# A change to a kernel

A Trainium2 kernel in raw Bass. Each change is traced through the code before it is run; then its result is given, and at the end why.

## The inputs

From the reference program:

~~~python
kernel_name = 'mk_xattn_ffn_d1_seqx_r4_a95ef8'
~~~

The reference program's inputs, by name, type and shape:

~~~text
x: float32 [8, 256, 512]
ctx_512: float32 [8, 256, 128]
L0_ffn_gate_w: float32 [512, 8]
L0_ffn_w_gate: float32 [8, 512, 352]
L0_ffn_w_up: float32 [8, 512, 352]
L0_ffn_w_down: float32 [8, 352, 512]
L0_ffn_sw_gate: float32 [512, 704]
L0_ffn_sw_up: float32 [512, 704]
L0_ffn_sw_down: float32 [704, 512]
~~~

## The kernel

This version passes the check below. Parts that the changes do not touch are left out, as marked.

~~~python
from contextlib import ExitStack
import concourse.bass as bass
from concourse import mybir
P = 128
F32 = mybir.dt.float32
F32R = mybir.dt.float32r
BF16 = mybir.dt.bfloat16
I32 = mybir.dt.int32
U32 = mybir.dt.uint32
ALU = mybir.AluOpType
ACT = mybir.ActivationFunctionType
AX_X = mybir.AxisListType.X
B, S, E = 8, 256, 512
KV, G, D = 8, 4, 16
H = KV * G
T = B * S
NT = T // P
ST = S // P
EC = E // P
HALF = KV // 2
# ... lines 21 to 24 left out
NE, TOP, HID = 8, 2, 352
SETS = 2
# ... lines 27 to 29 left out
W_COLS = DOWN_AT + HC * E
PIECES = 4
SLOT_TILES = (TOP * T) // P + NE - 1
LOOP_TILES = 4
# ... lines 34 to 40 stand in the diff
Q_RUNS = ((0, 3, 0, 1), (0, 2, 3, 1), (0, 1, 5, 1))
K_RUNS = ((0, 1, 0, 3), (1, 1, 3, 2), (2, 1, 5, 1))
ROWS = TERMS * D
ROWS_MAX = ROWS + 2
def rsqrt_newton(eng, chain, out, variance, v, t):
    chain(eng.tensor_scalar(v, variance, EPS, None, ALU.add))
    chain(eng.tensor_scalar(out.bitcast(I32), v.bitcast(I32), -0.5, RSQRT_SEED, ALU.mult, ALU.add))
    chain(eng.tensor_scalar(v, v, -0.5, None, ALU.mult))
    for _ in range(NEWTON):
        chain(eng.tensor_tensor(t, out, out, ALU.mult))
        chain(eng.tensor_tensor(t, t, v, ALU.mult))
        chain(eng.scalar_tensor_tensor(out=out, in0=t, scalar=1.5, in1=out, op0=ALU.add, op1=ALU.mult))
# ... lines 53 to 74 left out
    for s, job, away in JOBS:
# ... lines 76 to 86 left out
def attention(nc, x_res, ident, ident_bf, ln2, x, ctx512, q_scr, k_scr, xg, sh, sl, shared_src):
    mean2, rstd2 = ln2
    x_dram = x.rearrange("b (t p) e -> b p t e", p=P)
    ctx_dram = ctx512.rearrange("b (t p) e -> b p t e", p=P)
    with ExitStack() as ctx:
        def sb(name, shape, dt=F32):
            return ctx.enter_context(nc.sbuf_tensor(name, shape, dt))
        def psum(name, shape, dt=F32):
            return ctx.enter_context(nc.psum_tensor(name, shape, dt))
        def sem(name):
            return ctx.enter_context(nc.semaphore(name))
        stats = sb("stats", [P, NT, 6])
        mean_var = sb("mean_var", [P, NT, 2])
        rstd = sb("rstd", [P, NT])
        var = sb("var", [P, NT])
        newton = sb("newton", [P, NT])
# ... lines 103 to 134 left out
        ln_step = sem("ln_step")
# ... lines 136 to 162 left out
        block = ctx.enter_context(nc.Block())
# ... lines 164 to 355 left out
        def _(dve):
            done = [0]
            def chain(ins):
                done[0] += 1
                ins.then_inc(ln_step, 1)
                dve.wait_ge(ln_step, done[0])
            def statistics(t0, t1):
# ... lines 363 to 375 stand in the diff
                t = ST * b + st
                nc.vector.tensor_scalar(xn[:, st], x_res[:, bass.ds(t, 1), :].rearrange("p o c -> p (o c)"), mean_var[:, bass.ds(t, 1), 0],
                                        rstd[:, bass.ds(t, 1)], ALU.subtract, ALU.mult).then_inc(xn_ready[st], 1)
            def query_rest(b, n, st):
# ... lines 380 to 382 left out
                nc.vector.tensor_tensor(q_rest[:], job_bank(f"query_{st}", n).rearrange("p (c s) -> p c s", s=P), q_part[:, n % 2, :, 0, st * P:(st + 1) * P],
                                        ALU.subtract).then_inc(job_read[f"query_{st}"], 1)
# ... lines 385 to 437 left out
            for b in range(2):
# ... lines 439 to 444 left out
                for st in range(ST):
# ... lines 446 to 449 left out
                    if b == 0:
# ... lines 451 to 454 left out
                        nc.vector.tensor_tensor(low, q_rest[:], middle, ALU.subtract).then_inc(q_split, 1)
            key_rest(1, 1)
            for k in range(KV):
                for st in range(ST):
                    take_max(0, 0, k, st)
                if k == HALF - 1:
                    split_max(0, 0, 0)
# ... lines 462 to 502 stand in the diff
                if job.startswith("out"):
                    half, st = job_index(job)
# ... lines 505 to 507 left out
            def do_job(name, b, n):
                if not name.startswith(("max", "out")):
                    bank = job_bank(name, n)
                if name.startswith("query"):
                    st = int(name[-1])
                    pe.wait_ge(xn_ready[st], b + 1)
                    for c in range(EC):
                        last = nc.tensor.transpose(bank[:, c * P:(c + 1) * P], xn[:, st, c * P:(c + 1) * P], ident[:])
# ... lines 516 to 608 left out
class Splitter:
    def __init__(self, nc, pool, stage, high_loaded, stage_loaded, split):
        self.nc, self.pool, self.stage = nc, pool, stage
        self.high_loaded, self.stage_loaded, self.split = high_loaded, stage_loaded, split
    @staticmethod
    def part(buffer, piece):
        col, rows, chunks, width, _ = piece
        return buffer[0:rows, col:col + chunks * width].rearrange("p (c j) -> p c j", j=width)
    def staged(self, k, piece):
        _, rows, chunks, width, _ = piece
# ... lines 619 to 623 left out
    def subtract(self, k, piece, high, low):
        self.pool.wait_ge(self.high_loaded[k % PIECES], 16 * (k // PIECES) + 16)
        self.pool.wait_ge(self.stage_loaded[k % 2], 16 * (k // 2) + 16)
# ... lines 627 to 633 stand in the diff
            return ctx.enter_context(nc.sbuf_tensor(name, shape, dt))
        def psum(name, shape, dt=F32):
            return ctx.enter_context(nc.psum_tensor(name, shape, dt))
        def sem(name):
            return ctx.enter_context(nc.semaphore(name))
        GT = 4
        xn = sb("xn2", [P, 2, E])
# ... lines 641 to 689 stand in the diff
                act.wait_ge(turned, t + 1)
                nc.scalar.activation(xt[:, (nt // GT) % 2, :, (nt % GT) * P:(nt % GT + 1) * P], ps_t[:, nt % 2].rearrange("p (c s) -> p c s", s=P),
                                     ACT.Copy).then_inc(copied, 1)
            for t in range(NT):
                copy_tile(t, t)
                if t % GT == GT - 1:
                    g = t // GT
# ... lines 697 to 703 stand in the diff
            def project(g):
                pe.wait_ge(copied, GT * g + GT)
                if g >= 1:
                    pe.wait_ge(lt_ready, g)
                for c in range(EC):
                    last = nc.tensor.matmul(ps_l[:], gw[:, c], xt[:, g % 2, c], start=(c == 0), stop=(c == EC - 1))
                last.then_inc(projected, 1)
            def turn_back(g):
                pe.wait_ge(lt_ready, g + 1)
                for j in range(GT):
                    last = nc.tensor.transpose(ps_r[:, GT * g + j], lt[:, g % 2, j * P:(j + 1) * P], ident[0:NE, 0:NE])
                last.then_inc(back, 1)
            for t in range(NT):
                pe.wait_ge(xn_ready, t + 1)
                if t >= 2:
                    pe.wait_ge(copied, t - 1)
                for c in range(EC):
                    last = nc.tensor.transpose(ps_t[:, t % 2, c * P:(c + 1) * P], xn[:, t % 2, c * P:(c + 1) * P], ident[:])
                last.then_inc(turned, 1)
                if t % GT == 1 and t > GT:
                    turn_back(t // GT - 1)
                if t % GT == 0 and t >= GT:
# ... lines 726 to 735 stand in the diff
            def chain(ins):
                done[0] += 1
                ins.then_inc(step, 1)
                dve.wait_ge(step, done[0])
            for t in range(NT):
                if t >= 2:
                    dve.wait_ge(turned, t - 1)
# ... lines 743 to 805 stand in the diff
    units = SETS * t_n
    r_n = SLOT_TILES if routed else 0
    tag = "a" if routed else "b"
    with ExitStack() as ctx:
        def sb(name, shape, dt=F32):
            return ctx.enter_context(nc.sbuf_tensor(name + tag, shape, dt))
        def psum(name, shape, dt=F32):
            return ctx.enter_context(nc.psum_tensor(name + tag, shape, dt))
        def sem(name):
            return ctx.enter_context(nc.semaphore(name + tag))
        x_in = sb("x_in", [P, 2 if routed else 1, E])
# ... lines 817 to 820 left out
        if routed:
            w_high, w_low = sb("w_high", [P, 2, W_COLS], F32R), sb("w_low", [P, 2, W_COLS], F32R)
            stage = sb("stage", [P, 2, UP_AT])
            to_sort = sb("to_sort", [P, 2, E])
            token = sb("token", [P, 1])
            y_out = to_sort
# ... lines 827 to 832 stand in the diff
        x_turned, x_high_ready, x_split = sem("x_turned"), sem("x_high_ready"), sem("x_split")
        up_done, silu_done, hidden_ready = sem("up_done"), sem("silu_done"), sem("hidden_ready")
        h_turned, h_high_ready, h_split = sem("h_turned"), sem("h_high_ready"), sem("h_split")
# ... lines 836 to 841 stand in the diff
        else:
            y_loaded = [sem(f"y_loaded{i}") for i in range(2)]
            part_ready, result_ready, stored = sem("part_ready"), sem("result_ready"), [sem(f"stored{i}") for i in range(2)]
        block = ctx.enter_context(nc.Block())
        @block.sync
        def _(sp):
            if routed:
                for par in range(2):
                    sp.wait_ge(sorted_[par], 16 * TOP * NT // 2)
# ... lines 851 to 869 left out
            else:
# ... lines 871 to 873 left out
                with sp.Fori(0, t_n) as m:
                    store(2 * m, 0, m)
                    store(2 * m + 1, 1, m + t_first)
                for par in range(2):
                    sp.wait_ge(stored[par], 16 * t_n)
        @block.gpsimd
        def _(pool):
            nc.gpsimd.memset(hidden[:, HID:], 0.0).then_inc(pad_set, 1)
            if routed:
# ... lines 883 to 906 stand in the diff
                    for k in some:
                        splitter.subtract(k, pieces[k], w_high[:, e % 2], w_low[:, e % 2])
                        if k + 2 < NE * PIECES:
                            splitter.load_stage(k + 2, pieces[k + 2])
            else:
                def gather(k, nk, par, t):
                    if nk >= 2:
                        pool.wait_ge(result_ready, k - 1)
                    for j in range(TOP):
                        pool.indirect_dma_start(out=y_in[:, par, j], out_offset=None, in_=y[:, :],
                                                in_offset=bass.IndirectOffsetOnAxis(ap=slots[:, j, t:t + 1], axis=0)).then_inc(y_loaded[par], 16)
# ... lines 918 to 923 left out
        def _(act):
            def x_part(a):
                act.wait_ge(x_turned, a + 1)
                nc.scalar.activation(x_high[:], ps_x[:], ACT.Copy).then_inc(x_high_ready, 1)
            def silu(q):
                act.wait_ge(up_done, q + 1)
                nc.scalar.activation(gated[:], ps_g[:, 0:HID], ACT.Silu).then_inc(silu_done, 1)
            def h_part(q):
                act.wait_ge(h_turned, q + 1)
                nc.scalar.activation(h_high[:], ps_h[:], ACT.Copy).then_inc(h_high_ready, 1)
            def shared_tile(m, last):
                silu(2 * m)
                h_part(2 * m)
                silu(2 * m + 1)
                if not last:
                    x_part(m + 1)
                h_part(2 * m + 1)
            x_part(0)
            with act.Fori(0, t_n - 1) as m:
                shared_tile(m, False)
            shared_tile(t_n - 1, not routed)
            if routed:
                with act.Fori(0, r_n - 1) as i:
                    silu(units + i)
                    x_part(t_n + i + 1)
                    h_part(units + i)
                silu(units + r_n - 1)
                h_part(units + r_n - 1)
        @block.vector
        def _(dve):
            def normalize(out_ap, t):
# ... lines 955 to 963 stand in the diff
            def hide(q):
                dve.wait_ge(silu_done, q + 1)
                nc.vector.tensor_tensor(hidden[:, 0:HID], ps_u[:, 0:HID], gated[:], ALU.mult).then_inc(hidden_ready, 1)
# ... lines 967 to 977 stand in the diff
                dve.wait_ge(down_done, 2 * m + 2)
                row = x_res[:, bass.ds(m + t_first, 1), :].rearrange("p o c -> p (o c)")
                nc.vector.tensor_tensor(row, row, ps_y[:], ALU.add).then_inc(y_read, 1)
            def combine(k, nk, par, m, t):
                if routed:
                    return
                dve.wait_ge(y_loaded[par], 32 * m + 32)
                if nk >= 2:
                    dve.wait_ge(stored[par], 16 * m)
                row = x_res[:, bass.ds(t, 1), :].rearrange("p o c -> p (o c)")
                nc.vector.scalar_tensor_tensor(out=result[:, par], in0=y_in[:, par, 0], scalar=weights_out[:, bass.ds(t, 1), 0], in1=row,
                                               op0=ALU.mult, op1=ALU.add).then_inc(part_ready, 1)
                dve.wait_ge(part_ready, k + 1)
                nc.vector.scalar_tensor_tensor(out=result[:, par], in0=y_in[:, par, 1], scalar=weights_out[:, bass.ds(t, 1), 1], in1=result[:, par],
                                               op0=ALU.mult, op1=ALU.add).then_inc(result_ready, 1)
# ... lines 993 to 1023 stand in the diff
                    shared_tile(m, 2)
            shared_tile(t_n - 1, t_n - 1)
            if routed:
                def copy_y(i, ni):
                    dve.wait_ge(down_done, units + i + 1)
                    if ni >= 2:
                        dve.wait_ge(y_stored[ni % 2], 8 * (i - ni % 2))
                    else:
                        dve.wait_ge(sorted_[ni], 16 * TOP * NT // 2)
# ... lines 1033 to 1051 left out
            else:
                add_shared(t_n - 1)
                dve.wait_ge(y_read, t_n)
# ... lines 1055 to 1065 stand in the diff
                if nq >= 1:
                    pe.wait_ge(hidden_ready, q)
                for bank, at in ((ps_g, 0), (ps_u, UP_AT)):
                    for c in range(EC):
                        cols = slice(at + c * HID, at + (c + 1) * HID)
                        for k, (x_part, w_part) in enumerate(((x_high, high), (x_high, low), (x_low, high))):
                            last = nc.tensor.matmul(bank[:, 0:HID], x_part[:, c], w_part(P, cols), start=(c == 0 and k == 0),
                                                    stop=(c == EC - 1 and k == 2))
                last.then_inc(up_done, 1)
            def turn_h(q, nq):
# ... lines 1076 to 1078 left out
                for c in range(HC):
                    last = nc.tensor.transpose(ps_h[:, c], hidden[:, c * P:(c + 1) * P], ident[:])
                last.then_inc(h_turned, 1)
            def down(q, high, low, first, final):
                pe.wait_ge(h_split, q + 1)
                for c in range(HC):
                    rows = P if c < HC - 1 else HID_TAIL
                    cols = slice(DOWN_AT + c * E, DOWN_AT + (c + 1) * E)
                    for k, (h_part, w_part) in enumerate(((h_high, high), (h_high, low), (h_low, high))):
                        last = nc.tensor.matmul(ps_y[:], h_part[0:rows, c], w_part(rows, cols), start=(first and c == 0 and k == 0),
                                                stop=(final and c == HC - 1 and k == 2))
                last.then_inc(down_done, 1)
            def shared(s):
# ... lines 1092 to 1107 stand in the diff
                    pe.wait_ge(y_read, m)
                down(2 * m, *shared(0), True, False)
# ... lines 1110 to 1119 stand in the diff
                return
            def planned(i):
                _, (expert, slot) = nc.values_load_multi_w_load_instructions(plan[0:1, bass.ds(i, 1), :].rearrange("p o k -> p (o k)"),
                                                                           engines=[mybir.EngineType.PE], min_val=0, max_val=NE)
# ... lines 1124 to 1136 left out
            def routed_step(i, ni):
                if ni >= 1:
                    last_tile = planned(i - 1)
                turn_routed(i + 1, ni + 1)
                if ni >= 1:
                    routed_down(i - 1, last_tile)
                else:
                    down(units - 1, *shared(1), False, True)
# ... lines 1145 to 1150 stand in the diff
            with pe.Fori(1, 1 + loops, LOOP_TILES) as i:
                for k in range(LOOP_TILES):
# ... lines 1153 to 1159 left out
def build(nc, x, ctx512, gate_w, w_gate, w_up, w_down, sw_gate, sw_up, sw_down, out):
    q_scr = nc.dram_tensor("q_scr", (B, E, TERMS, S), BF16, kind="Internal").ap()
    k_scr = nc.dram_tensor("k_scr", (B, KV * D, TERMS, S), BF16, kind="Internal").ap()
    xg = nc.dram_tensor("x_sorted", (SLOT_ROWS, E), F32, kind="Internal").ap()
    y = nc.dram_tensor("y_sorted", (SLOT_TILES * P, E), F32, kind="Internal").ap()
    with ExitStack() as ctx:
        def sb(name, shape, dt=F32):
            return ctx.enter_context(nc.sbuf_tensor(name, shape, dt))
        x_res = sb("x_res", [P, NT, E])
        ident = sb("ident", [P, P])
        ident_bf = sb("ident_bf", [P, P], BF16)
        mean2, rstd2 = sb("mean2", [P, NT]), sb("rstd2", [P, NT])
        top_w = sb("top_w", [P, NT, TOP])
        slots = sb("slots", [P, TOP, NT], U32)
# ... lines 1174 to 1183 stand in the diff
    import concourse.bacc as _bacc
    from concourse import mybir as _mybir
# ... lines 1186 to 1196 left out
~~~

## The check

Each version is built for the chip and then run in the instruction-level simulator with its race detector on. The run must end, and the outputs must be finite and agree with the reference within bounds. A version can fail by a data race, a semaphore race, a deadlock, NaN or inf, wrong values, a read of memory that it has not written, or a refusal by the build. The simulator fills memory that was never written with NaN and refuses most reads of bytes that still belong to an earlier tile. The race detector takes semaphore waits and drains, with what follows from them, as order. Queue order serves between TensorE's matmuls and transposes, except in the row-tile case below; on another engine it does not order a compute instruction's write after an earlier compute instruction's read, whatever the distance. It also counts as data races, when nothing orders them, two engines on one PSUM bank and 32-partition quadrant, reads included; two matmuls from different row tiles of one tiling mode into one bank and quadrant; and two Pool instructions in which different Q7 cores both read or both write the same 16 partitions, the cores being counted from each operand's start partition. A wait on an engine's compute instruction covers its earlier compute instructions. Most reads of SBUF or PSUM bytes last written under another tensor's name are refused, padding included.

## Change 1, to the kernel above

~~~diff
--- before.py
+++ after.py
@@ -34,7 +34,8 @@
 ZERO_TILES = -(-SLOT_TILES // B)
 SLOT_ROWS = ZERO_TILES * B * P
 NA = NT // 2
-UNITS_A = SETS * NA
+SORT_AT = 3
+SORT_TILES = NT // 4
 Q_PART = (0, 1, 2, 0, 1, 0)
 K_PART = (0, 0, 0, 1, 1, 2)
 TERMS = len(Q_PART)
@@ -363,13 +364,17 @@
                 for t in range(t0, t1):
                     nc.vector.bn_stats(stats[:, t], x_res[:, t]).then_inc(ln_step, 1)
                     done[0] += 1
+                deviations(t0, t1)
+            def deviations(t0, t1, mean_out=None, rstd_out=rstd):
                 dve.wait_ge(ln_step, done[0])
                 for t in range(t0, t1):
                     nc.vector.bn_aggr(mean_var[:, t], stats[:, t]).then_inc(ln_step, 1)
                     done[0] += 1
                 dve.wait_ge(ln_step, done[0])
                 some = slice(t0, t1)
-                rsqrt_newton(nc.vector, chain, rstd[:, some], mean_var[:, some, 1], var[:, some], newton[:, some])
+                if mean_out is not None:
+                    chain(nc.vector.tensor_copy(mean_out[:, some], mean_var[:, some, 0]))
+                rsqrt_newton(nc.vector, chain, rstd_out[:, some], mean_var[:, some, 1], var[:, some], newton[:, some])
             def normalize(b, n, st):
                 if n >= 1:
                     dve.wait_ge(job_done[f"query_{st}"], b)
@@ -462,41 +467,34 @@
                 if k == HALF:
                     max_to_rows(0, 0, 0)
             split_max(0, 0, 1)
-            def statistics_2(t0, t1):
-                for t in range(t0, t1):
-                    nc.vector.bn_aggr(mean_var[:, t], stats[:, t]).then_inc(ln_step, 1)
-                    done[0] += 1
-                dve.wait_ge(ln_step, done[0])
-                some = slice(t0, t1)
-                chain(nc.vector.tensor_copy(mean2[:, some], mean_var[:, some, 0]))
-                rsqrt_newton(nc.vector, chain, rstd2[:, some], mean_var[:, some, 1], var[:, some], newton[:, some])
             def bn_stats_2(t):
                 dve.wait_ge(added, 4 * (t // ST) + 2 + t % ST + 1)
                 nc.vector.bn_stats(stats[:, t], x_res[:, t]).then_inc(ln_step, 1)
                 done[0] += 1
             def turn(b, n):
                 for k in range(KV):
-                    if n == 0 and k == 2:
-                        statistics(4 * ST, NT)
                     if n + 2 < B and k < ST:
                         normalize(b + 2, n + 2, k)
                     for tc in range(ST):
                         if n + 1 < B:
                             take_max(b + 1, n + 1, k, tc)
                         job(2 * k + tc, b, n)
+                        if n == 0 and 4 * ST + 2 * k + tc < NT:
+                            nc.vector.bn_stats(stats[:, 4 * ST + 2 * k + tc], x_res[:, 4 * ST + 2 * k + tc]).then_inc(ln_step, 1)
+                            done[0] += 1
                         if n == B - 1 and 2 * k + tc >= 2:
                             bn_stats_2(2 * k + tc - 2)
                     if n + 1 < B and k % HALF == HALF - 1:
                         split_max(b + 1, n + 1, k // HALF)
+                if n == 0:
+                    deviations(4 * ST, NT)
             each_batch(dve, turn)
-            dve.wait_ge(ln_step, done[0])
-            statistics_2(0, NT - ST)
+            deviations(0, NT - ST, mean2, rstd2)
             for st in range(ST):
                 normalize_out(B - 1, B - 1, f"out_b{st}")
             for st in range(ST):
                 bn_stats_2(NT - ST + st)
-            dve.wait_ge(ln_step, done[0])
-            statistics_2(NT - ST, NT)
+            deviations(NT - ST, NT, mean2, rstd2)
         @block.tensor
         def _(pe):
             def bank_free(job, b):
@@ -627,7 +625,7 @@
         self.nc.gpsimd.tensor_tensor(self.part(low, piece), self.staged(k, piece), self.part(high, piece).bitcast(F32),
                                      ALU.subtract).then_inc(self.split, 1)
         self.pool.wait_ge(self.split, k + 1)
-def gating(nc, x_res, ident, gate_w, ln2, weights_out, slots, plan, ends):
+def router(nc, x_res, ident, gate_w, ln2, exps):
     mean, rstd = ln2
     with ExitStack() as ctx:
         def sb(name, shape, dt=F32):
@@ -641,49 +639,17 @@
         xt = sb("xt2", [P, 2, EC, GT * P])
         gw = sb("gw", [P, EC, NE])
         lt = sb("lt", [NE, 2, GT * P])
-        logits = sb("logits", [P, NT, NE])
-        best = sb("best", [P, NT, NE])
-        index = sb("index", [P, NT, NE], U32)
-        index_f = sb("index_f", [P, TOP, NT])
         row_max = sb("row_max", [P, NT])
-        row_sum = sb("row_sum", [P, NT])
-        expert_no = sb("expert_no", [P, NE])
-        chosen = [sb(f"chosen{k}", [P, NT, NE]) for k in range(TOP)]
-        mask = sb("mask", [P, NT, NE], BF16)
-        before = sb("before", [P, P], BF16)
-        ones = sb("ones", [P, P], BF16)
-        scan = [sb(f"scan{i}", [P, NT, NE]) for i in range(2)]
-        place = sb("place", [P, NT, NE])
-        picked = sb("picked", [P, NT, NE])
-        tiles_i = sb("tiles_i", [P, NE], I32)
-        tiles = sb("tiles", [P, NE])
-        end_sum = [sb(f"end_sum{i}", [P, NE]) for i in range(2)]
-        tile_no = sb("tile_no", [1, SLOT_TILES])
-        passed = sb("passed", [1, SLOT_TILES, NE])
-        expert_of = sb("expert_of", [1, SLOT_TILES])
-        expert_i = sb("expert_i", [1, SLOT_TILES], I32)
         ps_t = psum("ps_t", [P, 2, EC * P])
         ps_l = psum("ps_l", [NE, GT * P])
         ps_r = psum("ps_r", [P, NT, NE])
-        ps_c = psum("ps_c", [P, 2, NT * NE])
-        gw_loaded, const_set = sem("gw_loaded"), sem("const_set")
+        gw_loaded = sem("gw_loaded")
         step, xn_ready, turned, copied = sem("g_step"), sem("g_xn"), sem("g_turned"), sem("g_copied")
-        projected, lt_ready, back, probs_exp, mask_ready, counted = (sem("g_" + s) for s in ("proj", "lt", "back", "exp", "mask", "count"))
-        max_sub = sem("g_maxsub")
+        projected, lt_ready, back, max_sub, exps_ready = (sem("g_" + s) for s in ("projected", "logits_t", "back", "max_sub", "exps"))
         block = ctx.enter_context(nc.Block())
         @block.sync
         def _(sp):
             sp.dma_start(gw[:], gate_w.rearrange("(c p) e -> p c e", p=P)).then_inc(gw_loaded, 16)
-        @block.gpsimd
-        def _(pool):
-            nc.gpsimd.memset(ones[:], 1.0).then_inc(const_set, 1)
-            pool.wait_ge(const_set, 1)
-            nc.gpsimd.affine_select(out=before[:], in_=ones[:], compare_op=ALU.is_gt, fill=0.0, base=0,
-                                    pattern=[[1, P]], channel_multiplier=-1).then_inc(const_set, 1)
-            pool.wait_ge(const_set, 2)
-            nc.gpsimd.iota(expert_no[:], pattern=[[1, NE]], base=0, channel_multiplier=0, allow_small_or_imprecise_dtypes=True).then_inc(const_set, 1)
-            pool.wait_ge(const_set, 3)
-            nc.gpsimd.iota(tile_no[:], pattern=[[1, SLOT_TILES]], base=0, channel_multiplier=0, allow_small_or_imprecise_dtypes=True).then_inc(const_set, 1)
         @block.scalar
         def _(act):
             def copy_tile(t, nt):
@@ -697,7 +663,7 @@
                     act.wait_ge(projected, g + 1)
                     nc.scalar.activation(lt[:, g % 2], ps_l[:], ACT.Copy).then_inc(lt_ready, 1)
             act.wait_ge(max_sub, 1)
-            nc.scalar.activation(logits[:], logits[:], ACT.Exp).then_inc(probs_exp, 1)
+            nc.scalar.activation(exps[:], exps[:], ACT.Exp).then_inc(exps_ready, 1)
         @block.tensor
         def _(pe):
             pe.wait_ge(gw_loaded, 16)
@@ -726,10 +692,6 @@
                     project(t // GT - 1)
             project(NT // GT - 1)
             turn_back(NT // GT - 1)
-            pe.wait_ge(mask_ready, 1)
-            pe.wait_ge(const_set, 2)
-            nc.tensor.matmul(ps_c[:, 0], before[:], mask[:].rearrange("p t e -> p (t e)"), start=True, stop=True)
-            nc.tensor.matmul(ps_c[:, 1], ones[:], mask[:].rearrange("p t e -> p (t e)"), start=True, stop=True).then_inc(counted, 1)
         @block.vector
         def _(dve):
             done = [0]
@@ -743,63 +705,134 @@
                 nc.vector.tensor_scalar(xn[:, t % 2], x_res[:, t], mean[:, t:t + 1], rstd[:, t:t + 1], ALU.subtract, ALU.mult).then_inc(xn_ready, 1)
             dve.wait_ge(back, NT // GT)
             chain(nc.vector.tensor_reduce(row_max[:], ps_r[:], AX_X, ALU.max))
-            nc.vector.tensor_tensor(logits[:], ps_r[:], row_max[:].unsqueeze(2).to_broadcast([P, NT, NE]), ALU.subtract).then_inc(max_sub, 1)
-            dve.wait_ge(probs_exp, 1)
-            chain(nc.vector.tensor_reduce(row_sum[:], logits[:], AX_X, ALU.add))
-            chain(nc.vector.reciprocal(row_sum[:], row_sum[:]))
-            chain(nc.vector.tensor_tensor(logits[:], logits[:], row_sum[:].unsqueeze(2).to_broadcast([P, NT, NE]), ALU.mult))
+            nc.vector.tensor_tensor(exps[:], ps_r[:], row_max[:].unsqueeze(2).to_broadcast([P, NT, NE]), ALU.subtract).then_inc(max_sub, 1)
+class Routing:
+    STEPS = 12
+    def __init__(self, nc, region, exps, weights_out, slots, plan, ends, ps_count, count_operands, sems):
+        self.nc, self.exps, self.weights_out, self.slots, self.plan, self.ends = nc, exps, weights_out, slots, plan, ends
+        self.step, self.const_set, self.mask_ready, self.counted, self.slots_ready, self.plan_ready = sems
+        self.before_tile, self.of_tile = (ps_count[:, k].rearrange("p (t e) -> p t e", e=NE) for k in range(2))
+        self.ps_count = ps_count
+        self.done = 0
+        at = 0
+        def scratch(shape, dt=F32):
+            nonlocal at
+            n = 1
+            for size in shape:
+                n *= size
+            words = n if dt != BF16 else n // 2
+            view = region[:, at:at + words].bitcast(dt)
+            at += words
+            if len(shape) == 1:
+                return view
+            return view.rearrange("p (a b) -> p a b", b=shape[1])
+        self.row_sum = scratch([NT])
+        self.best = scratch([NT, NE])
+        self.index = scratch([NT, NE], U32)
+        self.index_f = scratch([TOP, NT])
+        self.chosen = [scratch([NT, NE]) for _ in range(TOP)]
+        self.mask, self.before, self.ones = count_operands
+        self.scan = [scratch([NT, NE]) for _ in range(2)]
+        self.place = scratch([NT, NE])
+        self.picked = scratch([NT, NE])
+        self.tiles_i = scratch([NE], I32)
+        self.tiles = scratch([NE])
+        self.end_sum = [scratch([NE]) for _ in range(2)]
+        self.expert_no = scratch([NE])
+        self.tile_no = scratch([SLOT_TILES])
+        self.passed = scratch([SLOT_TILES, NE])
+        self.expert_of = scratch([SLOT_TILES])
+        self.expert_i = scratch([SLOT_TILES], I32)
+        self.kept = [scratch([E]) for _ in range(SORT_AT)]
+    def constants(self, pool):
+        nc, set_ = self.nc, self.const_set
+        nc.gpsimd.memset(self.ones, 1.0).then_inc(set_, 1)
+        pool.wait_ge(set_, 1)
+        nc.gpsimd.affine_select(out=self.before, in_=self.ones, compare_op=ALU.is_gt, fill=0.0, base=0,
+                                pattern=[[1, P]], channel_multiplier=-1).then_inc(set_, 1)
+        pool.wait_ge(set_, 2)
+        nc.gpsimd.iota(self.expert_no, pattern=[[1, NE]], base=0, channel_multiplier=0, allow_small_or_imprecise_dtypes=True).then_inc(set_, 1)
+        pool.wait_ge(set_, 3)
+        nc.gpsimd.iota(self.tile_no[0:1], pattern=[[1, SLOT_TILES]], base=0, channel_multiplier=0, allow_small_or_imprecise_dtypes=True).then_inc(set_, 1)
+        pool.wait_ge(set_, 4)
+    def count(self, pe):
+        pe.wait_ge(self.mask_ready, 1)
+        pe.wait_ge(self.const_set, 2)
+        mask = self.mask.rearrange("p t e -> p (t e)")
+        self.nc.tensor.matmul(self.ps_count[:, 0], self.before, mask, start=True, stop=True)
+        self.nc.tensor.matmul(self.ps_count[:, 1], self.ones, mask, start=True, stop=True).then_inc(self.counted, 1)
+    def running_sum(self, dve, buffers, n, doublings):
+        for d in doublings:
+            away, src, dst = 1 << d, buffers[d % 2], buffers[1 - d % 2]
+            self.note(dve, self.nc.vector.tensor_copy(dst[:, 0:away], src[:, 0:away]))
+            self.chain(dve, self.nc.vector.tensor_tensor(dst[:, away:n], src[:, away:n], src[:, 0:n - away], ALU.add))
+    def note(self, dve, ins):
+        self.done += 1
+        ins.then_inc(self.step, 1)
+    def chain(self, dve, ins):
+        self.note(dve, ins)
+        dve.wait_ge(self.step, self.done)
+    def vector_step(self, dve, k):
+        nc = self.nc
+        exps, best, index, index_f, chosen, scan, place, tiles = (self.exps, self.best, self.index, self.index_f, self.chosen,
+                                                                  self.scan, self.place, self.tiles)
+        total, end = scan[(NT.bit_length() - 1) % 2], self.end_sum[(NE.bit_length() - 1) % 2]
+        if k == 0:
+            self.chain(dve, nc.vector.tensor_reduce(self.row_sum, exps[:], AX_X, ALU.add))
+            self.chain(dve, nc.vector.reciprocal(self.row_sum, self.row_sum))
+            self.chain(dve, nc.vector.tensor_tensor(exps[:], exps[:], self.row_sum.unsqueeze(2).to_broadcast([P, NT, NE]), ALU.mult))
+        elif k == 1:
             for t in range(NT):
-                nc.vector.max(best[:, t], logits[:, t]).then_inc(step, 1)
-            done[0] += NT
-            dve.wait_ge(step, done[0])
+                self.note(dve, nc.vector.max(best[:, t], exps[:, t]))
+            dve.wait_ge(self.step, self.done)
+        elif k == 2:
             for t in range(NT):
-                nc.vector.max_index(index[:, t], best[:, t], logits[:, t]).then_inc(step, 1)
-            done[0] += NT
-            dve.wait_ge(step, done[0])
-            nc.vector.tensor_copy(weights_out[:], best[:, :, 0:TOP])
-            chain(nc.vector.tensor_copy(index_f[:], index[:, :, 0:TOP].rearrange("p t k -> p k t")))
-            dve.wait_ge(const_set, 4)
-            for k in range(TOP):
-                chain(nc.vector.tensor_tensor(chosen[k][:], expert_no[:].unsqueeze(1).to_broadcast([P, NT, NE]),
-                                              index_f[:, k].unsqueeze(2).to_broadcast([P, NT, NE]), ALU.is_equal))
-            nc.vector.tensor_tensor(mask[:], chosen[0][:], chosen[1][:], ALU.add).then_inc(mask_ready, 1)
-            dve.wait_ge(counted, 1)
-            chain(nc.vector.tensor_copy(scan[0][:], ps_c[:, 1].rearrange("p (t e) -> p t e", e=NE)))
-            away, src = 1, 0
-            while away < NT:
-                nc.vector.tensor_copy(scan[1 - src][:, 0:away], scan[src][:, 0:away]).then_inc(step, 1)
-                done[0] += 1
-                chain(nc.vector.tensor_tensor(scan[1 - src][:, away:NT], scan[src][:, away:NT], scan[src][:, 0:NT - away], ALU.add))
-                away, src = 2 * away, 1 - src
-            total = scan[src]
-            chain(nc.vector.tensor_tensor(place[:], total[:], ps_c[:, 1].rearrange("p (t e) -> p t e", e=NE), ALU.subtract))
-            chain(nc.vector.tensor_tensor(place[:], place[:], ps_c[:, 0].rearrange("p (t e) -> p t e", e=NE), ALU.add))
-            chain(nc.vector.tensor_scalar(tiles_i[:], total[:, NT - 1], float(P - 1), None, ALU.add))
-            chain(nc.vector.tensor_scalar(tiles_i[:], tiles_i[:], P.bit_length() - 1, None, ALU.logical_shift_right))
-            chain(nc.vector.tensor_copy(tiles[:], tiles_i[:]))
-            chain(nc.vector.tensor_copy(end_sum[0][:], tiles[:]))
-            away, src = 1, 0
-            while away < NE:
-                nc.vector.tensor_copy(end_sum[1 - src][:, 0:away], end_sum[src][:, 0:away]).then_inc(step, 1)
-                done[0] += 1
-                chain(nc.vector.tensor_tensor(end_sum[1 - src][:, away:NE], end_sum[src][:, away:NE], end_sum[src][:, 0:NE - away], ALU.add))
-                away, src = 2 * away, 1 - src
-            end = end_sum[src]
-            chain(nc.vector.tensor_tensor(tiles[:], end[:], tiles[:], ALU.subtract))
-            chain(nc.vector.tensor_scalar(tiles[:], tiles[:], float(P), None, ALU.mult))
-            chain(nc.vector.tensor_tensor(place[:], place[:], tiles[:].unsqueeze(1).to_broadcast([P, NT, NE]), ALU.add))
-            for k in range(TOP):
-                chain(nc.vector.tensor_tensor(picked[:], place[:], chosen[k][:], ALU.mult))
-                chain(nc.vector.tensor_reduce(index_f[:, k], picked[:], AX_X, ALU.add))
-            chain(nc.vector.tensor_copy(slots[:], index_f[:]))
-            chain(nc.vector.tensor_tensor(passed[:], tile_no[:].unsqueeze(2).to_broadcast([1, SLOT_TILES, NE]),
-                                          end[0:1].unsqueeze(1).to_broadcast([1, SLOT_TILES, NE]), ALU.is_ge))
-            chain(nc.vector.tensor_reduce(expert_of[:], passed[:], AX_X, ALU.add))
-            chain(nc.vector.tensor_scalar(expert_i[:], expert_of[:], float(NE - 1), None, ALU.min))
-            chain(nc.vector.tensor_copy(plan[:, 0:SLOT_TILES, 0], expert_i[:]))
-            chain(nc.vector.tensor_scalar(plan[:, 0:SLOT_TILES, 1], expert_i[:], 1, None, ALU.bitwise_and))
-            chain(nc.vector.tensor_copy(ends[:], end[0:1]))
-def feed_forward(nc, tiles, routed, x_res, ident, ln2, shared_w, slots, plan, ends, xg, y, out, weights_out, expert_w):
+                self.note(dve, nc.vector.max_index(index[:, t], best[:, t], exps[:, t]))
+            dve.wait_ge(self.step, self.done)
+        elif k == 3:
+            self.note(dve, nc.vector.tensor_copy(self.weights_out[:], best[:, :, 0:TOP]))
+            self.chain(dve, nc.vector.tensor_copy(index_f, index[:, :, 0:TOP].rearrange("p t k -> p k t")))
+            dve.wait_ge(self.const_set, 4)
+            for c in range(TOP):
+                self.chain(dve, nc.vector.tensor_tensor(chosen[c], self.expert_no.unsqueeze(1).to_broadcast([P, NT, NE]),
+                                                        index_f[:, c].unsqueeze(2).to_broadcast([P, NT, NE]), ALU.is_equal))
+            nc.vector.tensor_tensor(self.mask, chosen[0], chosen[1], ALU.add).then_inc(self.mask_ready, 1)
+        elif k == 4:
+            dve.wait_ge(self.counted, 1)
+            self.chain(dve, nc.vector.tensor_copy(scan[0], self.of_tile))
+            self.running_sum(dve, scan, NT, (0, 1))
+        elif k == 5:
+            self.running_sum(dve, scan, NT, range(2, NT.bit_length() - 1))
+        elif k == 6:
+            self.chain(dve, nc.vector.tensor_tensor(place, total, self.of_tile, ALU.subtract))
+            self.chain(dve, nc.vector.tensor_tensor(place, place, self.before_tile, ALU.add))
+            self.chain(dve, nc.vector.tensor_scalar(self.tiles_i, total[:, NT - 1], float(P - 1), None, ALU.add))
+            self.chain(dve, nc.vector.tensor_scalar(self.tiles_i, self.tiles_i, P.bit_length() - 1, None, ALU.logical_shift_right))
+            self.chain(dve, nc.vector.tensor_copy(tiles, self.tiles_i))
+        elif k == 7:
+            self.chain(dve, nc.vector.tensor_copy(self.end_sum[0], tiles))
+            self.running_sum(dve, self.end_sum, NE, range(NE.bit_length() - 1))
+        elif k == 8:
+            self.chain(dve, nc.vector.tensor_tensor(tiles, end, tiles, ALU.subtract))
+            self.chain(dve, nc.vector.tensor_scalar(tiles, tiles, float(P), None, ALU.mult))
+            self.chain(dve, nc.vector.tensor_tensor(place, place, tiles.unsqueeze(1).to_broadcast([P, NT, NE]), ALU.add))
+        elif k == 9:
+            for c in range(TOP):
+                self.chain(dve, nc.vector.tensor_tensor(self.picked, place, chosen[c], ALU.mult))
+                self.chain(dve, nc.vector.tensor_reduce(index_f[:, c], self.picked, AX_X, ALU.add))
+            nc.vector.tensor_copy(self.slots[:], index_f).then_inc(self.slots_ready, 1)
+        elif k == 10:
+            passed, expert_of, expert_i = (a[0:1] for a in (self.passed, self.expert_of, self.expert_i))
+            self.chain(dve, nc.vector.tensor_tensor(passed, self.tile_no[0:1].unsqueeze(2).to_broadcast([1, SLOT_TILES, NE]),
+                                                    end[0:1].unsqueeze(1).to_broadcast([1, SLOT_TILES, NE]), ALU.is_ge))
+            self.chain(dve, nc.vector.tensor_reduce(expert_of, passed, AX_X, ALU.add))
+            self.chain(dve, nc.vector.tensor_scalar(expert_i, expert_of, float(NE - 1), None, ALU.min))
+        else:
+            plan, expert_i = self.plan, self.expert_i[0:1]
+            nc.vector.tensor_copy(plan[:, 0:SLOT_TILES, 0], expert_i).then_inc(self.plan_ready, 1)
+            nc.vector.tensor_scalar(plan[:, 0:SLOT_TILES, 1], expert_i, 1, None, ALU.bitwise_and).then_inc(self.plan_ready, 1)
+            nc.vector.tensor_copy(self.ends[:], end[0:1]).then_inc(self.plan_ready, 1)
+def feed_forward(nc, tiles, routed, exps, x_res, ident, ln2, shared_w, slots, plan, ends, xg, y, out, weights_out, expert_w):
     mean, rstd = ln2
     sh, sl = shared_w
     t_first, t_n = tiles
@@ -827,6 +860,8 @@
         else:
             y_in = sb("y_in", [P, 2, TOP, E])
             result = sb("result", [P, 2, E])
+        def tokens(nm):
+            return routing.kept[nm] if routed and nm < SORT_AT else x_in[:, 0]
         ps_x, ps_g, ps_u = psum("ps_x", [P, EC, P]), psum("ps_g", [P, 512]), psum("ps_u", [P, 512])
         ps_h, ps_y = psum("ps_h", [P, HC, P]), psum("ps_y", [P, E])
         x_normed, x_loaded = sem("x_normed"), [sem(f"x_loaded{i}") for i in range(2)]
@@ -836,6 +871,11 @@
         down_done, y_read = sem("down_done"), sem("y_read")
         pad_set = sem("pad_set")
         if routed:
+            ps_count = psum("ps_count", [P, 2, NT * NE])
+            slots_ready, plan_ready = sem("slots_ready"), sem("plan_ready")
+            count_operands = [sb(name, shape, BF16)[:] for name, shape in (("mask", [P, NT, NE]), ("before", [P, P]), ("ones", [P, P]))]
+            sems = tuple(sem(name) for name in ("routing_step", "const_set", "mask_ready", "counted")) + (slots_ready, plan_ready)
+            routing = Routing(nc, w_low[:, 1].bitcast(F32), exps, weights_out, slots, plan, ends, ps_count, count_operands, sems)
             sort_ready, sorted_ = sem("sort_ready"), [sem(f"sorted{i}") for i in range(2)]
             high_loaded, stage_loaded, weights_split = [sem(f"high_loaded{i}") for i in range(PIECES)], [sem(f"stage_loaded{i}") for i in range(2)], sem("weights_split")
             y_stored, buffer_free = [sem(f"y_stored{i}") for i in range(2)], sem("buffer_free")
@@ -883,24 +923,36 @@
                 pool.wait_ge(pad_set, 1)
                 nc.gpsimd.memset(token[:], 0.0).then_inc(pad_set, 1)
                 pool.wait_ge(pad_set, 2)
+                routing.constants(pool)
+                pool.wait_ge(slots_ready, 1)
                 def scatter(t, par):
-                    pool.wait_ge(sort_ready, t + 1)
+                    if t < SORT_AT:
+                        pool.wait_ge(x_normed, t + 1)
+                    else:
+                        pool.wait_ge(sort_ready, t - SORT_AT + 1)
+                    tile = routing.kept[t] if t < SORT_AT else to_sort[:, par]
                     for k in range(TOP):
                         pool.indirect_dma_start(out=xg[:, :], out_offset=bass.IndirectOffsetOnAxis(ap=slots[:, k, t:t + 1], axis=0),
-                                                in_=to_sort[:, par], in_offset=None).then_inc(sorted_[par], 16)
+                                                in_=tile, in_offset=None).then_inc(sorted_[par], 16)
                 for t in range(NT):
                     scatter(t, t % 2)
                 g, u, d = expert_w
+                pool.wait_ge(plan_ready, 3)
                 splitter = Splitter(nc, pool, stage, high_loaded, stage_loaded, weights_split)
                 pieces = [piece for e in range(NE) for piece in weight_pieces(g[e], u[e], d[e])]
                 for k in range(2):
                     splitter.load_stage(k, pieces[k])
                 for e in range(NE):
+                    if e == 1:
+                        for par in range(2):
+                            pool.wait_ge(sorted_[par], 16 * TOP * NT // 2)
+                        pool.wait_ge(plan_ready, 3)
                     if e >= 2:
                         end = pool.value_load(ends[0:1, e - 2:e - 1], min_val=0, max_val=SLOT_TILES)
                         pool.wait_ge(down_done, end + units)
+                    if e >= 1:
                         nc.gpsimd.tensor_tensor(token[:], token[:], token[:], ALU.add).then_inc(buffer_free, 1)
-                        pool.wait_ge(buffer_free, e - 1)
+                        pool.wait_ge(buffer_free, e)
                     some = range(PIECES * e, PIECES * e + PIECES)
                     for k in some:
                         splitter.load_high(k, pieces[k], w_high[:, e % 2])
@@ -955,9 +1007,9 @@
                 return nc.vector.tensor_scalar(out_ap, x_res[:, bass.ds(t, 1), :].rearrange("p o c -> p (o c)"), mean[:, bass.ds(t, 1)],
                                                rstd[:, bass.ds(t, 1)], ALU.subtract, ALU.mult)
             def x_norm(m, nm):
-                if nm >= 1:
+                if nm > (SORT_AT if routed else 0):
                     dve.wait_ge(x_turned, m)
-                normalize(x_in[:, 0], m + t_first).then_inc(x_normed, 1)
+                normalize(tokens(nm), m + t_first).then_inc(x_normed, 1)
             def x_part(a):
                 dve.wait_ge(x_high_ready, a + 1)
                 nc.vector.tensor_tensor(x_low[:], ps_x[:], x_high[:].bitcast(F32), ALU.subtract).then_inc(x_split, 1)
@@ -967,11 +1019,16 @@
             def h_part(q):
                 dve.wait_ge(h_high_ready, q + 1)
                 nc.vector.tensor_tensor(h_low[:], ps_h[:], h_high[:].bitcast(F32), ALU.subtract).then_inc(h_split, 1)
-            def to_scatter(m, nm, k):
-                if not routed or nm >= NT // 4:
+            def beside(m, nm, k):
+                if not routed or nm >= SORT_AT + SORT_TILES:
                     return
-                t, nt, par = 4 * m + k, 4 * nm + k, k % 2
-                if nt >= 2:
+                if nm < SORT_AT:
+                    routing.vector_step(dve, 4 * nm + k)
+                    return
+                t, nt, par = 4 * (m - SORT_AT) + k, 4 * (nm - SORT_AT) + k, k % 2
+                if nt < SORT_AT:
+                    return
+                if nt >= SORT_AT + 1:
                     dve.wait_ge(sorted_[par], 16 * (t - par))
                 normalize(to_sort[:, par], t).then_inc(sort_ready, 1)
             def add_shared(m):
@@ -993,31 +1050,33 @@
             def shared_tile(m, nm):
                 last = nm == t_n - 1
                 hide(2 * m)
-                to_scatter(m, nm, 0)
+                beside(m, nm, 0)
                 if not last:
-                    x_norm(m + 1, 1)
+                    x_norm(m + 1, nm + 1)
                 if nm >= 1:
                     add_shared(m - 1)
                 h_part(2 * m)
-                to_scatter(m, nm, 1)
+                beside(m, nm, 1)
                 if nm >= 1 and not routed:
                     dve.wait_ge(y_read, m)
                     combine(2 * m - 1, nm, 1, m - 1, m - 1 + t_first)
                 hide(2 * m + 1)
-                to_scatter(m, nm, 2)
+                beside(m, nm, 2)
                 if routed or not last:
                     x_part(m + 1)
                 h_part(2 * m + 1)
-                to_scatter(m, nm, 3)
+                beside(m, nm, 3)
                 combine(2 * m, 2 * nm, 0, m, m)
             x_norm(0, 0)
             x_part(0)
             shared_tile(0, 0)
             if routed:
-                with dve.Fori(1, NT // 4) as m:
-                    shared_tile(m, 1)
-                with dve.Fori(NT // 4, t_n - 1) as m:
-                    shared_tile(m, NT // 4)
+                for m in range(1, SORT_AT + 1):
+                    shared_tile(m, m)
+                with dve.Fori(SORT_AT + 1, SORT_AT + SORT_TILES) as m:
+                    shared_tile(m, SORT_AT + 1)
+                for m in range(SORT_AT + SORT_TILES, t_n - 1):
+                    shared_tile(m, m)
             else:
                 shared_tile(1, 1)
                 with dve.Fori(2, t_n - 1) as m:
@@ -1055,11 +1114,11 @@
                 combine(2 * t_n - 1, 2, 1, t_n - 1, t_n - 1 + t_first)
         @block.tensor
         def _(pe):
-            def turn_x(a, na, buffer=0):
+            def turn_x(a, na, source):
                 if na >= 1:
                     pe.wait_ge(x_split, a)
                 for c in range(EC):
-                    last = nc.tensor.transpose(ps_x[:, c], x_in[:, buffer, c * P:(c + 1) * P], ident[:])
+                    last = nc.tensor.transpose(ps_x[:, c], source[:, c * P:(c + 1) * P], ident[:])
                 last.then_inc(x_turned, 1)
             def up(q, nq, a, high, low):
                 pe.wait_ge(x_split, a + 1)
@@ -1092,16 +1151,18 @@
                 return (lambda rows, cols: sh[0:rows, s, cols]), (lambda rows, cols: sl[0:rows, s, cols])
             def turn_routed(i, ni):
                 pe.wait_ge(x_loaded[ni % 2], 8 * (i - ni % 2) + 16)
-                turn_x(t_n + i, 1, 1 - ni % 2)
+                turn_x(t_n + i, 1, x_in[:, 1 - ni % 2])
             def shared_tile(m, nm, last):
                 up(2 * m, nm, m, *shared(0))
+                if routed and nm == 1:
+                    routing.count(pe)
                 if nm >= 1:
                     down(2 * m - 1, *shared(1), False, True)
                 turn_h(2 * m, nm)
                 up(2 * m + 1, 1, m, *shared(1))
                 if not last:
                     pe.wait_ge(x_normed, m + 2)
-                    turn_x(m + 1, 1)
+                    turn_x(m + 1, 1, tokens(nm + 1))
                 elif routed:
                     turn_routed(0, 0)
                 if nm >= 1:
@@ -1110,10 +1171,11 @@
                 turn_h(2 * m + 1, 1)
             pe.wait_ge(pad_set, 1)
             pe.wait_ge(x_normed, 1)
-            turn_x(0, 0)
+            turn_x(0, 0, tokens(0))
             shared_tile(0, 0, False)
-            with pe.Fori(1, t_n - 1) as m:
-                shared_tile(m, 1, False)
+            shared_tile(1, 1, False)
+            with pe.Fori(2, t_n - 1) as m:
+                shared_tile(m, 2, False)
             shared_tile(t_n - 1, 1, True)
             if not routed:
                 down(units - 1, *shared(1), False, True)
@@ -1145,6 +1207,7 @@
                 next_tile = planned(i + 1)
                 turn_h(units + i, 1)
                 routed_up(i + 1, next_tile)
+            pe.wait_ge(plan_ready, 3)
             routed_up(0, planned(0))
             routed_step(0, 0)
             loops = (r_n - 2) // LOOP_TILES * LOOP_TILES
@@ -1174,10 +1237,11 @@
         plan, ends = sb("plan", [1, SLOT_TILES + LOOP_TILES, 2], I32), sb("ends", [1, NE], I32)
         sh, sl = sb("shared_high", [P, SETS, W_COLS], F32R), sb("shared_low", [P, SETS, W_COLS], F32R)
         attention(nc, x_res, ident, ident_bf, (mean2, rstd2), x, ctx512, q_scr, k_scr, xg, sh, sl, (sw_gate, sw_up, sw_down))
-        gating(nc, x_res, ident, gate_w, (mean2, rstd2), top_w, slots, plan, ends)
-        feed_forward(nc, (0, NA), True, x_res, ident, (mean2, rstd2), (sh, sl), slots, plan, ends, xg, y, None, top_w, (w_gate, w_up, w_down))
-        feed_forward(nc, (NA, NT - NA), False, x_res, ident, (mean2, rstd2), (sh, sl), slots, plan, ends, xg, y,
-                     out.rearrange("b s e -> (b s) e"), top_w, None)
+        exps = sb("exps", [P, NT, NE])
+        router(nc, x_res, ident, gate_w, (mean2, rstd2), exps)
+        common = (x_res, ident, (mean2, rstd2), (sh, sl), slots, plan, ends, xg, y)
+        feed_forward(nc, (0, NA), True, exps, *common, None, top_w, (w_gate, w_up, w_down))
+        feed_forward(nc, (NA, NT - NA), False, None, *common, out.rearrange("b s e -> (b s) e"), top_w, None)
 _INS = ["x", "ctx_512", "L0_ffn_gate_w", "L0_ffn_w_gate", "L0_ffn_w_up", "L0_ffn_w_down", "L0_ffn_sw_gate", "L0_ffn_sw_up", "L0_ffn_sw_down"]
 def kernel(**inputs):
     import numpy as _np
~~~

### Trace

**1. The hunks, in order.**
- Constants: `UNITS_A` goes; `SORT_AT = 3` and `SORT_TILES = 4` arrive.
- Attention: `statistics` hands its second half to `deviations`. At `n == 0`, `bn_stats` of tiles 8..15 is spread over the first eight `job` calls, and `deviations(4 * ST, NT)` ends that turn. `statistics_2` becomes `deviations(..., mean2, rstd2)`.
- `gating` becomes `router`, which ends with Exp on `exps`. The Pool constants, `ps_c` and the counting leave it.
- `Routing`: 12 vector steps, scratch in `w_low[:, 1]`, plus `constants` and `count`.
- `feed_forward`: `ps_count`, mask/before/ones, new semaphores, and `tokens(nm)`, which puts tiles 0..2 in `kept`.
- Pool: constants, `slots_ready`, changed scatter source, `plan_ready`, extra waits at e = 1, `buffer_free` from e = 1.
- Vector: `beside` and unrolled tiles. PE: `count`, `turn_x` with a source, tile 1 peeled, `plan_ready` wait. `build`: `exps`.

**2. Attention statistics.** `4 * ST + 2 * k + tc` runs 8..15 for k = 0..3, tc = 0..1, so all eight tiles are covered once. `deviations` waits `ln_step >= done[0]`, then aggregates. The first use of tile 8 is `normalize(b + 2, n + 2, k)` at n = 2, after the n = 0 turn. The reads of `x_res` now begin at k = 0 rather than k = 2. The waits for the loads of `x_res` are in left-out lines; the printed lines show no load wait between those two places.

At the end, `deviations(0, 14, mean2, rstd2)` rewrites `mean_var`, which earlier `normalize` calls read. The wait on `ln_step` for the later `bn_stats_2` covers those earlier Vector reads. `rstd2` is separate from `rstd`.

**3. Router.** `tensor_reduce` of `ps_r` is chained, the subtraction takes one PSUM input and signals `max_sub`, and ACT waits it before Exp in place. `exps` is fully written before use. `exps_ready` has no waiter; the next reader of `exps` is in the following Block. `exps` sits in build's own stack, so its name and bytes outlive the router.

**4. Scratch size.** Words: 16 + 128 + 128 + 32 = 304; chosen and scan 512 → 816; place and picked 256 → 1072; tiles_i, tiles, end_sum 32 → 1104; expert_no 8, tile_no 39, passed 312, expert_of 39, expert_i 39 → 1541; kept 3 × 512 → 3077. `W_COLS` = 2 × 1408 + 3 × 512 = 4352 (`UP_AT` taken as EC × HID). It fits. New bytes per partition are 512 for `exps` and 3 × 256 for the bf16 tiles, a small growth. `ps_count` is 1024 bytes, within one bank; with five one-bank tensors there are six of eight.

**5. The sums.** NT = 16 gives four doublings, the last from buffer 1 into 0; `total = scan[4 % 2] = scan[0]` matches. Step 4 does d = 0, 1 and step 5 does d = 2, 3. NE = 8 gives three, ending in buffer 1; `end_sum[3 % 2]` matches. Each doubling's add is waited, and that covers the preceding copy. `tile_no` is read at step 10, after step 3's `const_set >= 4`.

**6. Can the count deadlock?** Step 3 raises `mask_ready` at the end of Vector's tile 0. PE reaches `count` after `up(2)`, which needs `x_split >= 2` and `hidden_ready >= 2`, both earlier in Vector's order. `turn_h(1)`, which Vector's `h_part(1)` needs, was issued before. `hide(2)` needs `up_done` 3, raised before `count`. Step 4 waits `counted >= 1`. Pool's constants need only `pad_set`. No cycle.

**7. Is `count` run twice?** PE's last call is `shared_tile(t_n - 1, 1, True)`, so `nm == 1` holds again at m = 7. The second pass writes `ps_count` and takes `counted` to 2. Is that write ordered after Vector's reads in steps 4 and 6? `up(14)` first waits `x_split >= 8`; Vector's increment follows those chained reads by several tiles. The mask, before and ones tensors are outside `w_low` and never rewritten, so the operands are intact. Nothing waits on `counted` later, and the second increment follows Vector's only wait. Redundant, not harmful. Within `count` both matmuls have `start=True` in one bank; the Trainium skill's PSUM page says such a start clears bits, not data, so the first product remains.

**8. `tokens` on both engines.** Vector: `x_norm(0..2)` write kept[0..2]; `x_norm(3, 3)` writes `x_in[:, 0]` for the first time, so needs no wait; `x_norm(4, 4)` waits `x_turned >= 4`, which is tile 3's transpose. PE: tile 0 turns kept[1], tile 1 turns kept[2], the loop from m = 2 uses `tokens(3)`, which is `x_in[:, 0]`. They agree. With `routed` false the threshold is 0, so `x_norm(1, 1)` waits as before.

**9. Sorting.** Unrolled nm = 3 gives t = 0..3; only t = 3 passes `nt < SORT_AT`, writing `to_sort[:, 1]` without a wait, its first write. The loop m = 4..6 gives t = 4..15. At t = 4 the wait is `sorted_[0] >= 64`: tiles 0 and 2 make 4 DMAs × 16 = 64, and tile 4's scatters are not issued until `sort_ready >= 2`. At t = 5, tiles 1 and 3 give 64. At t = 15 the wait is 224, seven odd tiles × 32. `sort_ready` reaches 13 = 15 - 3 + 1. `beside(7, ...)` returns. Pool needs `slots_ready` from step 9 at m = 2, before any of Vector's waits on scatters, so this does not cycle.

**10. Is `w_low[:, 1]` overwritten too early?** At e = 0 Pool fills side 0 only. Before e = 1 it waits both `sorted_` to 16 × 2 × 8 = 256, so the DMAs from `kept` have landed, and `plan_ready >= 3`, which covers Vector's scratch accesses. The PE transposes of `kept` are covered too: Pool waited `sort_ready` for tile 15, raised after Vector waited `x_turned >= 4`. `buffer_free` now rises once per e >= 1 and is waited at e, so counts match. The reuse is the same tensor name.

**11. Plan and ends.** `expert_i` and `end` are chained before step 11; its three instructions are independent and each raises `plan_ready`. PE waits 3 before `planned(0)`, Pool before `value_load`. Steps 0..11 fall in nm = 0..2 exactly. Step 9's `slots_ready` increment is on the copy itself.

**12. Operands.** Pool touches only SBUF. Step 6 reads PSUM once per instruction. Transposes read an F32 view of an F32R tensor with an F32 identity, so widths match; whether the builder objects to F32 writes in an F32R tensor is not shown.

**13. Weighing.** The riskiest access is scratch and `kept` in `w_low[:, 1]` against the e = 1 weight split; `pool.wait_ge(sorted_[par], 16 * TOP * NT // 2)` with `plan_ready` closes it. The second `count` is closed by `x_split`. What remains is the unseen load waits of `x_res` and the F32R view. The forecast is a pass.

Verdict before the run: it passes the check (chance of passing: 79 in 100).

### Result

The version passed the check.

## Why change 1 passed

A near version failed with a data race:

~~~text
RaceCondition: Single-core race (core 0)
WRITE(w_lowa) without proper synchronization with prior op READ(w_lowa) which is PE instruction #2171, but this WRITE is only synchronized with PE instructions through #2145.
Prior Instruction I-5870 :  PE Matmult out=[dt.float32@ps_counta_set+128:[[256, 128], [1, 128]]] in=[dt.bfloat16@w_lowa_set+9824:[[17408, 128], [1, 128]], dt.bfloat16@w_lowa_set+10080:[[17408, 128], [1, 128]]] start_tensor_calc=True stop_tensor_calc=True tile_size=(128, 128) tile_position=(0, 0)  update:S[counteda]++1
[cut]
~~~

From that version to this one (the hunks that bear on the fault; one other is left out):

~~~diff
--- before.py
+++ after.py
@@ -732,7 +732,5 @@
         self.index_f = scratch([TOP, NT])
         self.chosen = [scratch([NT, NE]) for _ in range(TOP)]
-        self.mask = scratch([NT, NE], BF16)
-        self.before = scratch([P], BF16)
-        self.ones = scratch([P], BF16)
+        self.mask, self.before, self.ones = count_operands
         self.scan = [scratch([NT, NE]) for _ in range(2)]
         self.place = scratch([NT, NE])
@@ -876,6 +874,7 @@
             ps_count = psum("ps_count", [P, 2, NT * NE])
             slots_ready, plan_ready = sem("slots_ready"), sem("plan_ready")
+            count_operands = [sb(name, shape, BF16)[:] for name, shape in (("mask", [P, NT, NE]), ("before", [P, P]), ("ones", [P, P]))]
             sems = tuple(sem(name) for name in ("routing_step", "const_set", "mask_ready", "counted")) + (slots_ready, plan_ready)
-            routing = Routing(nc, w_low[:, 1].bitcast(F32), exps, weights_out, slots, plan, ends, ps_count, sems)
+            routing = Routing(nc, w_low[:, 1].bitcast(F32), exps, weights_out, slots, plan, ends, ps_count, count_operands, sems)
             sort_ready, sorted_ = sem("sort_ready"), [sem(f"sorted{i}") for i in range(2)]
             high_loaded, stage_loaded, weights_split = [sem(f"high_loaded{i}") for i in range(PIECES)], [sem(f"stage_loaded{i}") for i in range(2)], sem("weights_split")
@@ -948,9 +947,11 @@
                         for par in range(2):
                             pool.wait_ge(sorted_[par], 16 * TOP * NT // 2)
+                        pool.wait_ge(plan_ready, 3)
                     if e >= 2:
                         end = pool.value_load(ends[0:1, e - 2:e - 1], min_val=0, max_val=SLOT_TILES)
                         pool.wait_ge(down_done, end + units)
+                    if e >= 1:
                         nc.gpsimd.tensor_tensor(token[:], token[:], token[:], ALU.add).then_inc(buffer_free, 1)
-                        pool.wait_ge(buffer_free, e - 1)
+                        pool.wait_ge(buffer_free, e)
                     some = range(PIECES * e, PIECES * e + PIECES)
                     for k in some:
~~~

The place most easily broken is the second `count`. PE calls `shared_tile(t_n - 1, 1, True)`, so `if routed and nm == 1:` holds at m = 7 as well as at m = 1. Nothing waits on that repeat's `counted` increment. In the near version its operands were scratch in `w_low[:, 1]`, which Pool overwrites at e = 1.

The message names the ones-matmul: output `ps_counta_set+128`, inputs at 9824 (mask) and 10080 (ones). Pool's order reaches PE only through Vector: `sort_ready` for tile 15 follows `h_part(13)`, hence `turn_h(13)`. After that come the 24 matmuls of `up(14)` and two of `count`. That makes 26, exactly the distance from #2145 to #2171. The first `count` is covered, since Vector waits `counted` in step 4 before it raises `sort_ready`, so the reader is the repeat.

Now `self.mask, self.before, self.ones = count_operands` and the `sb(name, shape, BF16)` tensors put the operands outside `w_low`, so Pool's write and the late read share no bytes. The added `pool.wait_ge(plan_ready, 3)` and the `buffer_free` wait at e = 1 reach Vector and Pool work, not the repeat. The deciding rule comes from the message: a write needs synchronisation with a prior read by another engine.

On a chip. No chip run of this version is shown, and a pass in the simulator leaves that open.

The trace in hindsight. The forecast was right. Step 7 decided it: it found the second `count` and closed it with "The mask, before and ones tensors are outside `w_low` and never rewritten"; the near version's message confirms that this placement matters. Step 13 names `sorted_` and `plan_ready` as closing the reuse of `w_low[:, 1]`; those cover scratch and `kept`, while the repeated `count` is closed only by the placement in step 7. Recounted: 3077 words of scratch in 4352, six banks, `sorted_` waits of 64 and 224, `x_split` 8. The pass settles two open doubts for the checker: the unprinted load waits of `x_res` (step 2) and F32 writes through the F32R tensor (step 12). Step 4 took `UP_AT` from a left-out line; the message's row of 17408 bf16 elements agrees with it.

To carry over. When scratch is placed in a buffer that another engine later refills, list every call of each reader, a peeled last tile that meets the same condition included. Check that the refill's waits cover the last read, or that its operands lie elsewhere.
